# A change to a kernel

A Trainium2 kernel in Tile. Each change is traced through the code before it is run; then its result is given, and at the end why.

## The inputs

From the reference program:

~~~python
kernel_name = 'mk_metaformer_d1_conv_nchw256_00edd8'
~~~

The reference program's inputs, by name, type and shape:

~~~text
x: float32 [4, 256, 32, 32]
L0_conv_norm_w: float32 [256]
L0_conv_norm_b: float32 [256]
L0_conv_skip_scale: float32 [1]
L0_conv_m_inw: float32 [4, 256, 64]
L0_conv_m_convw: float32 [4, 128, 4]
L0_conv_m_convb: float32 [4, 128]
L0_conv_m_xpw: float32 [4, 36, 128]
L0_conv_m_dtw: float32 [4, 128, 4]
L0_conv_m_dtb: float32 [4, 128]
L0_conv_m_alog: float32 [4, 128, 16]
L0_conv_m_d: float32 [4, 128]
L0_conv_m_outw: float32 [4, 64, 128]
L0_conv_qdw_w: float32 [4, 64, 3]
L0_conv_qdw_b: float32 [4]
L0_conv_qpw_w: float32 [4, 4, 1]
L0_conv_qpw_b: float32 [4]
L0_conv_rdw_w: float32 [256, 1, 3]
L0_conv_rdw_b: float32 [256]
L0_conv_rpw_w: float32 [256, 256, 1]
L0_conv_rpw_b: float32 [256]
L0_conv_fdw_w: float32 [512, 1, 3]
L0_conv_fdw_b: float32 [512]
L0_conv_fpw_w: float32 [256, 512, 1]
L0_conv_fpw_b: float32 [256]
L0_conv_lc_w: float32 [256, 1, 3]
L0_conv_lc_b: float32 [256]
L0_conv_attn_inw: float32 [768, 256]
L0_conv_attn_inb: float32 [768]
L0_conv_attn_outw: float32 [256, 256]
L0_conv_attn_outb: float32 [256]
L0_conv_lgn_w: float32 [256]
L0_conv_lgn_b: float32 [256]
L0_conv_fc_w: float32 [256, 512]
L0_conv_fc_b: float32 [256]
L0_conv_dwc_w: float32 [256, 1, 3, 3]
L0_conv_dwc_b: float32 [256]
L0_conv_proj_w: float32 [256, 256]
L0_conv_proj_b: float32 [256]
L0_ffn_Wg: float32 [256, 8]
L0_ffn_bg: float32 [8]
L0_ffn_W1: float32 [8, 256, 1024]
L0_ffn_b1: float32 [8, 1024]
L0_ffn_W2: float32 [8, 1024, 256]
L0_ffn_b2: float32 [8, 256]
~~~

## The kernel

This version passes the check below. Parts that the changes do not touch are left out, as marked.

~~~python
from contextlib import ExitStack
import concourse.bass as bass
import concourse.tile as tile
from concourse import mybir
from concourse.bass import ds, ts
from concourse.masks import make_identity
from concourse._compat import with_exitstack
F32 = mybir.dt.float32
AF = mybir.ActivationFunctionType
ALU = mybir.AluOpType
AX = mybir.AxisListType
P = 128
C = 256
NC2 = C // P
HH = WW = 32
N = HH * WW
HALF = 512
NB, DM, DIN, DS, DTR, KC = 4, 64, 128, 16, 4, 4
NHEAD, HD = 8, 32
NE, DFF = 8, 1024
NHC = DFF // P
LEFT = KC - 1
_VECS = [
# ... lines 24 to 27 left out
    ("fdw_w", 12), ("lc_w", 6), ("dwc_w", 18), ("b1", NE * NHC),
]
_AT = {}
_ncol = 0
for _n, _k in _VECS:
    _AT[_n] = _ncol
# ... lines 34 to 41 left out
def kernel_body(ctx: ExitStack, tc: tile.TileContext, *args):
    nc = tc.nc
    B = args[0].shape[0]
    fpool = ctx.enter_context(tc.tile_pool(name="flag", bufs=1))
# ... lines 46 to 54 left out
def network(
    ctx: ExitStack,
    tc: tile.TileContext,
    x: bass.AP,
    vecs: bass.AP,
    inwT: bass.AP,
    xpwT: bass.AP,
    dtwT: bass.AP,
    moutT: bass.AP,
    qdwT: bass.AP,
    qpwT: bass.AP,
    rpwT: bass.AP,
    fpwT: bass.AP,
    wqkT: bass.AP,
    wvT: bass.AP,
    vbias: bass.AP,
    aoutT: bass.AP,
    fcT: bass.AP,
    projT: bass.AP,
    Wg: bass.AP,
    bg: bass.AP,
    W1: bass.AP,
    W2: bass.AP,
    b2: bass.AP,
    out: bass.AP,
    sums=None,
    bad=None,
):
    nc = tc.nc
# ... lines 84 to 90 stand in the diff
    XL = [dram.tile([P, NC2, N], F32, name=f"XL_{b}") for b in range(B)]
    XD = {b: dram.tile([P, NC2, N], F32, name=f"XD_{b}") for b in (2, 3) if b < B}
    V = cpool.tile([P, NCOL], F32, name="V")
    nc.scalar.dma_start(V, vecs)
    def col(name, i=0, rows=slice(0, P)):
        at = _AT[name] + i
        return V[rows, at : at + 1]
    ident = cpool.tile([P, P], F32, name="ident")
    make_identity(nc, ident)
    ones_mean = cpool.tile([P, P], F32, name="ones_mean")
    nc.gpsimd.memset(ones_mean, 1.0 / C)
    eps6 = cpool.tile([P, 1], F32, name="eps6")
    nc.gpsimd.memset(eps6, 1e-6)
    eps5 = cpool.tile([P, 1], F32, name="eps5")
    nc.gpsimd.memset(eps5, 1e-5)
    eps11 = cpool.tile([P, 1], F32, name="eps11")
    nc.gpsimd.memset(eps11, 1e-11)
    added = cpool.tile([P, 1], F32, name="added")
    nc.gpsimd.memset(added, ADDED)
# ... lines 110 to 116 stand in the diff
        name="act8", bufs=8
# ... lines 118 to 124 stand in the diff
        name="spread", bufs=4, space=bass.MemoryType.DRAM
    ) as spread:
        XN = {}
        def place_xn(b):
            xn = XN[b] = act8.tile([P, NC2, N + LEFT], F32, tag="a8", name=f"xn_{b}")
            nc.gpsimd.memset(xn[:, :, 0:LEFT], 0.0)
            for c in range(NC2):
                nc.sync.dma_start(xn[:, c, LEFT:], x[b, ts(c, P), :])
        place_xn(0)
        later = []
        def load(ap, name, eng=None):
            t = wp.tile(list(ap.shape), F32, name=name)
            if eng is None:
# ... lines 138 to 166 left out
        def later_weights():
# ... lines 168 to 175 left out
            for i in range(4):
                nc.sync.dma_start(qpwT_s[32 * i : 32 * i + NB, :], qpwT)
                if i % 2 == 0:
                    at = _AT["qdw_b"]
                    nc.sync.dma_start(qdw_b[32 * i : 32 * i + NB, :], vecs[0:NB, at : at + 1])
# ... lines 181 to 191 left out
            for i in range(4):
                at = _AT["qk_b"] + i // 2
                nc.sync.dma_start(
                    qk_b[ts(i, HD), :], vecs[ds(64 * (i % 2), HD), at : at + 8 : 2]
# ... lines 196 to 208 left out
            for m in range(NC2):
                for ci in range(NC2):
                    nc.tensor.transpose(
                        turned[:, ds(m * C + ci * P, P)], aoutT_s[:, ci, ts(m, P)], ident
                    )
            yield 1
            nc.vector.tensor_tensor(
                ob, obp[:, 0:NC2], V[:, _AT["attn_outb"] : _AT["attn_outb"] + NC2], ALU.add
# ... lines 217 to 227 left out
            nc.vector.tensor_tensor(
                prb, prp[:, 0:NC2], V[:, _AT["proj_b"] : _AT["proj_b"] + NC2], ALU.add
# ... lines 230 to 238 left out
            nc.vector.tensor_tensor(
                fcT_s, fcT_s, fcm.to_broadcast([P, 2 * NC2, C]), ALU.subtract
            )
            fbp = ps_tile("fbp")
            for c in range(NC2):
                nc.tensor.matmul(
                    fbp[:, 0:1], ones_mean, col("fc_b", c), start=(c == 0), stop=(c == NC2 - 1)
                )
            yield 1
            nc.vector.tensor_tensor(
                fcb, V[:, _AT["fc_b"] : _AT["fc_b"] + NC2], fbp[:, 0:1].to_broadcast([P, NC2]),
# ... lines 250 to 270 left out
        GD, GS = DIN // 32, DS // 4
        states = [ts(i, 32) for i in range(4)]
        quads = wp.tile([P, 32], F32, name="quads")
        nc.vector.tensor_reduce(quads, ident.rearrange("p (s g) -> p g s", s=4), AX.X, ALU.add)
        A = wp.tile([P, GD, NB, GS], F32, name="A")
# ... lines 276 to 279 left out
        al = act4.tile([P, GD, NB * DS], F32, tag="a4", name="al")
        logs = vecs[:, _AT["alog"] : _AT["alog"] + NB * DS]
# ... lines 282 to 285 left out
        def weights():
            for n in range(NB):
                diag = a2(f"diag_{n}").rearrange("p (k d) -> p k d", k=KC)
                at = _AT["convw"] + n * KC
                nc.vector.tensor_tensor(
                    diag, ident.rearrange("p (a d) -> p a d", a=1).to_broadcast([P, KC, P]),
                    V[:, at : at + KC].rearrange("p (k a) -> p k a", a=1).to_broadcast([P, KC, P]),
                    ALU.mult,
                )
                taps = ps(f"taps_{n}")
# ... lines 296 to 299 left out
                for i in range(2):
                    r = ts(i, DM)
                    nc.vector.tensor_tensor(
                        inwk[r, n], taps[r].rearrange("p (k d) -> p k d", k=KC)[:, ts(i, 2), :],
                        inuT_s[r, n].rearrange("p (a d) -> p a d", a=1).to_broadcast([DM, 2, DIN]),
                        ALU.mult,
                    )
            for n in range(NB):
                xp = ps(f"xpw_{n}")
                nc.tensor.transpose(xp[0:DTR, 0:P], xpwT_s[:, n, 0:DTR], ident)
# ... lines 310 to 312 left out
                wd = ps(f"wd_{n}")
                nc.tensor.matmul(wd[:, 0:P], xpw[:, 0:P], dtw_s[:, n, :], start=True, stop=True)
                nc.scalar.copy(wdt[:, n, :], wd[:, 0:P])
            for i, r in enumerate(states):
                nc.scalar.activation(
                    A[r].rearrange("p g n s -> p (g n s)"),
# ... lines 319 to 321 left out
                    AF.Exp,
                )
            yield 1
            nc.vector.tensor_scalar(A, A, -1.0, None, ALU.mult)
            nc.vector.tensor_scalar(skips, ident, col("skip"), None, ALU.mult)
            for n in range(NB):
                nc.vector.tensor_scalar(keeps[:, n, :], ident, col("dskip", n), None, ALU.mult)
        def ps(name):
            return psum.tile([P, HALF], F32, tag="ps", name=name)
        def a8(name, shape=(P, NC2, N)):
            return act8.tile(list(shape), F32, tag="a8", name=name)
        def a8_padded(name):
            t = act8.tile([P, NC2, N + 2], F32, tag="a8", name=name)
            nc.gpsimd.memset(t[:, :, 0:1], 0.0)
            nc.gpsimd.memset(t[:, :, N + 1 : N + 2], 0.0)
            return t
        def a4(name, shape=(P, N)):
            return act4.tile(list(shape), F32, tag="a4", name=name)
        def a2(name, rows=P):
            return act2.tile([rows, HALF], F32, tag="a2", name=name)
        def half(h):
            return ts(h, HALF)
# ... lines 344 to 348 left out
        def root(r, var, eps, scale=1.0):
            log_exp()
            nc.scalar.activation(r, var, AF.Ln, bias=eps, scale=scale)
            nc.scalar.activation(r, r, AF.Exp, scale=-0.5)
        def product(name, w, co, chunks, kept=None, at=0):
            out = ps(name)
            if kept is not None:
                nc.tensor.matmul(out, ident, kept, start=True, stop=False)
# ... lines 357 to 362 left out
        def column_mean(name, chunks):
            out = ps(name)
            for ci, chunk in enumerate(chunks):
                nc.tensor.matmul(
                    out, ones_mean, chunk, start=(ci == 0), stop=(ci == len(chunks) - 1)
# ... lines 368 to 378 left out
        def depthwise3(dst, c, src, c_src, w, wi, bias):
            nc.scalar.activation(
                dst[:, c, :], src[:, c_src, 0:N], AF.Identity, bias=bias, scale=col(w, 3 * wi)
            )
            yield 1
            for k in (1, 2):
                nc.vector.scalar_tensor_tensor(
                    dst[:, c, :], src[:, c_src, k : k + N], col(w, 3 * wi + k), dst[:, c, :],
# ... lines 387 to 389 left out
        def depthwise3_both(dst, src, w, bias):
            for k in range(3):
                for c in range(NC2):
                    if k == 0:
                        nc.vector.tensor_scalar(
                            dst[:, c, :], src[:, c, 0:N], col(w, 3 * c), col(bias, c),
                            ALU.mult, ALU.add,
                        )
                    else:
                        nc.vector.scalar_tensor_tensor(
                            dst[:, c, :], src[:, c, k : k + N], col(w, 3 * c + k), dst[:, c, :],
# ... lines 401 to 406 left out
        def first_normalised():
            xn = XN[0]
            def part(c, h):
                return xn[:, c, ds(LEFT + h * HALF, HALF)]
# ... lines 411 to 421 left out
            for h in range(2):
                root(r1[:, half(h)], var[h], eps6)
                root(r2[:, half(h)], var[h], eps11, scale=1.0 + 1e-5)
# ... lines 425 to 434 left out
        def normalised(b):
            place_xn(b)
            xn = XN[b]
            def part(c, h):
                return xn[:, c, ds(LEFT + h * HALF, HALF)]
# ... lines 440 to 448 left out
            for h in range(2):
# ... lines 450 to 457 left out
                root(r2[:, half(h)], var, eps11, scale=1.0 + 1e-5)
# ... lines 459 to 473 left out
        def own_taps(b, c, xl):
            xd = a4(f"taps_{b}_{c}")
            nc.scalar.activation(
                xd, xl, AF.Identity, bias=col("fdw_b", c), scale=col("fdw_w", 3 * c + 1)
            )
            yield 1
            for k, to, at in (
                (0, slice(1, N), slice(0, N - 1)), (2, slice(0, N - 1), slice(1, N)),
# ... lines 482 to 494 left out
        T = {}
        LEAD = 3
        NSTEP = GS * GD
        def where(n):
            return n // 2, slice((n % 2) * DM, (n % 2) * DM + DM)
        def stack_x(b, n, h):
# ... lines 501 to 503 left out
            for i in range(2):
                nc.sync.dma_start(
                    T[b, n, "xd"][ts(i, DM), half(h)],
                    XN[b][rows, c, ds(1 + 2 * i + h * HALF, HALF)],
                )
        def project_u(b, n, h):
            up = T[b, n, h, "up"] = ps(f"up_{b}_{n}_{h}")
            xd = T[b, n, "xd"]
            nc.tensor.matmul(up, inwk[:, n, 1, :], xd[:, half(h)], start=True, stop=False)
            if h == 0:
                nc.tensor.matmul(
                    up[:, 1:HALF], inwk[:, n, 0, :], xd[:, 0 : HALF - 1], start=False, stop=True
                )
            else:
                nc.tensor.matmul(
                    up, inwk[:, n, 0, :], xd[:, ds(HALF - 1, HALF)], start=False, stop=True
                )
        def project_z(b, n, h):
            c, rows = where(n)
            zp = T[b, n, h, "zp"] = ps(f"zp_{b}_{n}_{h}")
            nc.tensor.matmul(
                zp, inzT_s[rows, c, :], XN[b][rows, c, ds(LEFT + h * HALF, HALF)],
# ... lines 526 to 541 left out
        def project_dt(b, n, h):
            dtp = T[b, n, h, "dtp"] = ps(f"dtp_{b}_{n}_{h}")
# ... lines 544 to 546 left out
        def softplus(b, n, h):
            dtp = T[b, n, h, "dtp"]
            low = T[b, n, h, "low"] = a2(f"low_{b}_{n}_{h}")
            over = T[b, n, h, "over"] = a2(f"over_{b}_{n}_{h}")
            nc.scalar.activation(low, dtp, AF.Abs, bias=col("dtb", n))
            nc.scalar.activation(over, dtp, AF.Relu, bias=col("dtb", n))
            nc.scalar.activation(low, low, AF.Exp, scale=-1.0)
            nc.scalar.activation(low, low, AF.Ln, bias=one)
        def sum_dt(b, n, h, eng=nc.gpsimd):
            both = T[b, n, h, "dt"] = actd.tile([P, 2, HALF], F32, tag="dt", name=f"dt_{b}_{n}_{h}")
            eng.tensor_tensor(both[:, 0, :], T[b, n, h, "low"], T[b, n, h, "over"], ALU.add)
        def times_u(b, n, h, eng=nc.gpsimd):
            both = T[b, n, h, "dt"]
            eng.tensor_tensor(
# ... lines 561 to 571 stand in the diff
                nc.tensor.matmul(
                    cp[ts(h, 2 * DS)], xpwT_s[:, n, DTR:], T[b, n, "u"][:, half(h)],
                    start=True, stop=True,
                )
        def copy_c(b, n):
            c_rows = a2(f"c_{b}_{n}", 4 * DS)
            nc.scalar.copy(c_rows, T[b, n, "cp"][0 : 4 * DS])
            for h in range(2):
                cd = T[b, n, h, "cd"] = spread.tile(
                    [DS, HALF], F32, tag="cd", name=f"cd_{b}_{n}_{h}"
                )
                nc.sync.dma_start(cd, c_rows[ds(2 * DS * h + DS, DS), :])
        def spread_c(b, n, h, q):
            t = T[b, n, h, "cs", q] = actc.tile([P, HALF], F32, tag="cs", name=f"cs_{b}_{n}_{h}_{q}")
            for i, r in enumerate(states):
                s = 4 * q + i
                nc.sync.dma_start(t[r], T[b, n, h, "cd"][s : s + 1, :].to_broadcast([32, HALF]))
        def spread_b(b, n, h, q):
            bs = T[b, n, h, "bs", q] = ps(f"bs_{b}_{n}_{h}_{q}")
            for i, r in enumerate(states):
                s = DTR + 4 * q + i
                nc.tensor.matmul(
                    bs[r], xpwT_s[:, n, s : s + 1].to_broadcast([P, 32]),
                    T[b, n, "u"][:, half(h)], start=True, stop=True,
                )
        def decay(b, n, h, i):
# ... lines 598 to 613 stand in the diff
            hs = a2(f"hs_{b}_{n}_{h}_{i}")
            if h == 0 and i == 0:
                T[b, n, "last"] = small.tile([P, NSTEP], F32, tag="last", name=f"last_{b}_{n}", bufs=2)
            last = T[b, n, "last"][:, i : i + 1]
            nc.vector.tensor_tensor_scan(
                hs, T[b, n, h, "dA", i], dBu, 0.0 if h == 0 else last, ALU.mult, ALU.add
            )
            if h == 0:
                ends.append((last, hs[:, HALF - 1 : HALF]))
            if ends and (h == 1 or len(ends) > 2):
                nc.scalar.copy(*ends.pop(0))
            dA = T[b, n, h, "dA", i]
            nc.gpsimd.tensor_tensor(dA, hs, T[b, n, h, "cs", q], ALU.mult)
        def sums_of(b, n, h, q):
            if q == 0:
                T[b, n, h, "yp"] = ps(f"yp_{b}_{n}_{h}")
                nc.tensor.matmul(
                    T[b, n, h, "yp"], keeps[:, n, :], T[b, n, "u"][:, half(h)],
                    start=True, stop=False,
                )
            for g in range(GD):
                nc.tensor.matmul(
                    T[b, n, h, "yp"][ts(g, 32)], quads, T[b, n, h, "dA", q * GD + g],
                    start=False, stop=(q == GS - 1),
                )
        def gather(b, n, h):
            y, z = a2(f"y_{b}_{n}_{h}"), T[b, n, "z"][:, half(h)]
            nc.scalar.copy(y, T[b, n, h, "yp"])
            nc.gpsimd.tensor_tensor(z, y, z, ALU.mult)
        def project_out(b, n, h):
# ... lines 644 to 646 left out
            op = T[b, c, h, "op"] = ps(f"op_{b}_{c}_{h}")
            nc.tensor.matmul(
                op, skips, XN[b][:, c, ds(LEFT + h * HALF, HALF)], start=True, stop=False
# ... lines 650 to 655 left out
        def add_skip(b, n, h):
# ... lines 657 to 661 left out
            nc.scalar.copy(XM[b][:, c, ds(1 + h * HALF, HALF)], T[b, c, h, "op"])
        before = {
            1: [(sums_of, GS - 1)], 3: [(gather,)], 6: [(project_out,)], 8: [(add_skip,)],
        }
# ... lines 666 to 677 left out
        parts = [(b, n, h) for b in range(B) for n in range(NB) for h in range(2)]
        def first_part():
# ... lines 680 to 682 left out
            for h in range(2):
# ... lines 684 to 689 left out
                if h == 0:
# ... lines 691 to 694 left out
                    for g in range(GD):
# ... lines 696 to 707 left out
        def scan(at, i, stop):
            b, n, h = parts[at]
            q, g = divmod(i, GD)
            if g == 1 and q + 1 < GS:
                spread_b(b, n, h, q + 1)
            if at > 0:
                for what, *args in before.get(i, ()):
                    if parts[at - 1] not in finished:
                        what(*parts[at - 1], *args)
            if at + 1 < len(parts):
                for what, *args in behind.get(i, ()):
                    if what is not spread_b or not stop:
                        what(*parts[at + 1], *args)
            nb, nn = (b, n + 1) if n + 1 < NB else (b + 1, 0)
            if nb < B:
                for what, *args in group[h].get(i, ()):
                    what(nb, nn, *args)
            if g == 0 and q + 1 < GS:
                spread_c(b, n, h, q + 1)
            if g == 1 and q > 0:
                sums_of(b, n, h, q - 1)
            ahead = i + LEAD
            if ahead < NSTEP:
# ... lines 731 to 741 stand in the diff
            finished.add(part)
            sums_of(*part, GS - 1)
            yield 1
            gather(*part)
            yield 2
            project_out(*part)
            yield 1
            add_skip(*part)
            yield 1
        def resume(at):
            spread_b(*parts[at], 0)
            for i in range(LEAD):
                decay(*parts[at], i)
            inflow(*parts[at], 0)
        XM2 = {}
        def convolutions(b):
            beside = b < B - 1
            xl = XM2[b] = a8_padded(f"xl_{b}")
            nc.sync.dma_start(xl[:, :, 1 : N + 1], XL[b])
# ... lines 761 to 771 left out
            qd, qs = ps(f"qd_{b}"), a2(f"qs_{b}")
            for k in range(3):
                for i in range(4):
                    h, c = divmod(i, 2)
                    nc.tensor.matmul(
                        qd[ts(i, 32)], qdwT_s[:, ds((3 * c + k) * NB, 32)],
                        xm[:, c, ds(k + h * HALF, HALF)],
# ... lines 779 to 784 left out
            def gate(c):
                gp = []
                for h in range(2):
                    gp.append(ps(f"gp_{b}_{c}_{h}"))
# ... lines 789 to 805 left out
            def gating():
                yield from in_turn(range(NC2), gate, keep)
                for c in range(NC2):
                    nc.gpsimd.tensor_tensor(
                        xm[:, c, 1 : N + 1], gs[c], xm[:, c, 1 : N + 1], ALU.mult
# ... lines 811 to 814 left out
            def mixed(at, r):
                co, h = at
                inner = xl[:, co, ds(1 + h * HALF, HALF)]
# ... lines 818 to 823 left out
            def own(at, r):
                co, h = at
                nc.scalar.copy(xl[:, co, ds(1 + h * HALF, HALF)], r)
            side = in_turn(
                CO_H if beside else [], lambda at: product(
                    f"fx_{b}_{at[0]}_{at[1]}", fpwT_s, at[0],
                    [d[0][:, ci, half(at[1])] for ci in range(NC2)],
                    xl[:, at[0], ds(1 + at[1] * HALF, HALF)],
# ... lines 832 to 837 left out
            def residual(at, r):
                co, h = at
                inner = xm[:, co, ds(1 + h * HALF, HALF)]
# ... lines 841 to 847 left out
            gated = in_turn(
                CO_H, lambda at: product(
                    f"rp_{b}_{at[0]}_{at[1]}", rpwT_s, at[0],
                    [first[1][:, ci, half(at[1])] for ci in range(NC2)],
                    xm[:, at[0], ds(1 + at[1] * HALF, HALF)] if beside else None,
# ... lines 853 to 865 left out
            yield from in_turn(
                CO_H, lambda at: product(
# ... lines 868 to 872 left out
                    xl[:, at[0], ds(1 + at[1] * HALF, HALF)] if beside else None,
# ... lines 874 to 877 left out
        def largest(b, g, q, k):
            each = a2(f"each_{b}_{g}")[:, 0 : 8 * N // P].rearrange(
                "p (i t h) -> p i t h", i=4, h=2
            )
            for i in range(4):
                r = ts(i, HD)
                for qt in range(N // P):
                    for h in range(2):
                        sp = ps(f"sp_{b}_{g}_{i}_{qt}_{h}")
# ... lines 887 to 892 left out
            mneg = a2(f"mneg_{b}_{g}")[:, 0 : 4 * N // P].rearrange("p (i a) -> p i a", a=1)
# ... lines 894 to 896 left out
            tp = ps(f"mT_{b}_{g}")
            nc.tensor.transpose(tp[0 : 4 * N // P, 0:P], mneg.rearrange("p i a -> p (i a)"), ident)
            mT = a2(f"mT_{b}_{g}", 4 * N // P)[:, 0:P]
            nc.scalar.copy(mT, tp[0 : 4 * N // P, 0:P])
            rows = a4(f"mrow_{b}_{g}")
            for i in range(4):
                nc.sync.dma_start(
                    rows[HD * i : HD * i + 1, :].rearrange("a (t x) -> a t x", x=P),
                    mT[ts(i, N // P), :],
# ... lines 906 to 908 left out
        NK = N // P
        def prepared(b):
            xm2 = XM2[b]
            v8 = a8(f"v8_{b}").rearrange("p c (t x) -> p (c t) x", x=C)
            def values(t2):
                vp = ps(f"vp_{b}_{t2}")
# ... lines 915 to 921 left out
            yield from in_turn(
                range(NK // 2), values,
# ... lines 924 to 930 left out
            yield from in_turn(
                [(g, w, h) for g in range(2) for w in range(2) for h in range(2)],
                lambda at: product(
                    f"qkp_{b}_{at[0]}_{at[1]}_{at[2]}", wqkT_s[:, :, 2 * at[1] + at[0], :], 0,
                    [xm2[:, ci, ds(1 + at[2] * HALF, HALF)] for ci in range(NC2)],
                ),
                lambda at, r: nc.scalar.activation(
                    qk[at[0]][:, at[1], half(at[2])], r, AF.Identity,
                    bias=qk_b[:, 2 * at[1] + at[0] : 2 * at[1] + at[0] + 1],
                ),
            )
        def attention(b):
            v8, qk = QKV.pop(b)
            rows = [
                largest(b, g, qk[g][:, 0, :], qk[g][:, 1, :]) if shifted else None
                for g in range(2)
            ]
            yield 1
# ... lines 949 to 955 stand in the diff
                        sts[i], k[r, ts(kt, P)], q[r, half(h)], start=True, stop=not shifted
                    )
                    if shifted:
                        nc.tensor.matmul(
                            sts[i], ones[HD * i : HD * i + 1, :],
                            rows[g][HD * i : HD * i + 1, half(h)], start=False, stop=True,
                        )
                es = [a2(f"e_{b}_{g}_{h}_{kt}_{i}") for i in range(4)]
                for i in range(4):
                    ins = nc.scalar.activation(es[i], sts[i], AF.Exp, scale=1.0 / HD**0.5)
                T["exps"] = ins if b == B - 1 else None
                return es
            log_exp()
            ahead = logits(*steps[0])
            pairs, accs, ending = [], [None, None], []
            def sum_pair():
                kt, acc, es = pairs.pop()
                for i in range(4):
                    nc.tensor.matmul(
                        acc[ts(i, HD)], ones[:, 0:HD], es[i], start=(kt == 1), stop=(kt == NK - 1)
                    )
            def end_block(g, h, values, total):
# ... lines 978 to 980 left out
                if shifted:
                    nc.scalar.activation(low, low, AF.Exp, scale=-1.0)
                else:
                    nc.vector.tensor_reduce(sums[:, 0, at : at + 1], total, AX.X, ALU.max)
                    nc.scalar.activation(
                        low, low, AF.Exp, scale=-1.0, accum_out=sums[:, 1, at : at + 1]
                    )
                nc.vector.tensor_tensor(out, values, low, ALU.mult)
            for at, (g, h, kt) in enumerate(steps):
                es = ahead
                if pairs and (kt % 2 or at > len(steps) - 6):
                    sum_pair()
# ... lines 993 to 999 stand in the diff
                        start=(kt == 0), stop=(kt == NK - 1),
                    )
                if kt % 2 == 0:
                    first = es
                else:
                    for i in range(4):
                        nc.vector.tensor_tensor(first[i], first[i], es[i], ALU.add)
                    pairs.append((kt, accs[1], first))
                    if ending:
                        end_block(*ending.pop())
                if kt == NK - 1:
                    ending.append((g, h, *accs))
# ... lines 1012 to 1027 left out
        def inverse_deviation(name, xc, alone, quick=False):
# ... lines 1029 to 1034 left out
            if alone:
# ... lines 1036 to 1041 left out
                for h in range(2):
                    root(r[:, half(h)], var[h], eps5)
                yield 1
            elif quick:
                sq, var = [], []
                for at in range(6):
# ... lines 1048 to 1051 left out
                    if 4 <= at:
                        root(r[:, half(at - 4)], var[at - 4], eps5)
                    yield 1
            else:
                for h in range(2):
# ... lines 1057 to 1060 left out
                    root(r[:, half(h)], var, eps5)
# ... lines 1062 to 1066 left out
        def joined(b):
# ... lines 1068 to 1073 left out
            both = [xloc[:, ci, :] for ci in range(NC2)] + oT
            yield from in_turn(
                CO_H, lambda at: product(
                    f"fc_{b}_{at[0]}_{at[1]}", fcT_s, at[0],
                    [v[:, half(at[1])] for v in both],
# ... lines 1079 to 1086 left out
            for c in range(NC2):
                nc.scalar.activation(
                    xc[:, c, :], xc[:, c, :], AF.Gelu, bias=col("lgn_b", c), scale=col("lgn_w", c)
# ... lines 1090 to 1094 left out
        def around(b):
            xc = XC.pop(b)
            mv = small.tile([P, NC2, 2], F32, tag="mv", name=f"mv_{b}")
            for c in range(NC2):
                st = small.tile([P, 2, 6], F32, tag="bn", name=f"bn_{b}_{c}", bufs=2)
# ... lines 1100 to 1104 left out
            root(rs[:, :, 0:1], mv[:, :, 1:2], eps5)
# ... lines 1106 to 1126 left out
            for k in (0, 1, 2, 3, 5, 6, 7, 8):
                (to_i, at_i), (to_j, at_j) = (edge(d - 1) for d in divmod(k, 3))
# ... lines 1129 to 1181 left out
        def judged():
# ... lines 1183 to 1190 left out
            nc.tensor.matmul(any_[0:1, 0:1], ones_mean[:, 0:1], most, start=True, stop=True)
            yield 4
            nc.vector.tensor_scalar(bad, any_[0:1, 0:1], 0.0, None, ALU.is_gt)
        def tiles():
# ... lines 1195 to 1209 left out
                s = order[n][0]
                return experts.counted >= experts.image_of(s) and (s < rest or s in tables)
            def sent(n):
                return T.get(("sent", experts.image_of(order[n][0])))
            tables_of = set()
            def table(n):
                tables_of.add(n)
                s, i = order[n]
                if s < rest and i == 0:
                    tables[s] = experts.series(s, temp)
            def load(n):
                s, i = order[n]
                if n == 0:
# ... lines 1223 to 1232 stand in the diff
                s, i = order[n]
                xs[n] = act4.tile(
                    [P, len(experts.blocks(s)), experts.ROW], F32, tag="a4", name=f"xs_{n}"
                )
                experts.rows(s, i, tables[s], xs[n])
            def front(n):
                s, i = order[n]
                got[n] += experts.front(
                    n, s, i, tables[s], xs.pop(n),
                    act4.tile([P, NC2, experts.width(s)], F32, tag="a4", name=f"xT_{n}"),
                )
            def ahead(n, at):
                if experts.placed and wide not in tables:
# ... lines 1246 to 1261 left out
            for n in range(len(order)):
                while n not in got or len(got[n]) == 4:
                    ahead(n, NHC)
# ... lines 1265 to 1276 left out
                hs = [
                    act8.tile(
                        [P, NHC // pieces, experts.width(s)], F32, tag="a8", name=f"hs_{n}_{k}"
# ... lines 1280 to 1334 left out
        with tc.manual_schedule(engines=ALL):
# ... lines 1336 to 1339 left out
            for b in range(B):
                for p in range(PARTS):
                    at = b * PARTS + p
                    stop = b > 0 and p == PARTS // 2 - 1 or at == len(parts) - 1
# ... lines 1344 to 1349 left out
                    if at == len(parts) - 1:
                        start(tiles())
                    for i in range(NSTEP):
# ... lines 1353 to 1376 left out
            start(
                flagged(finish_part(len(parts) - 1), "whole", B - 1),
# ... lines 1379 to 1393 left out
            for b in range(SOON):
                experts.turn(b, a8(f"o_{b}"))
        experts.run(experts.tables, a8, a4, a2)
def queue_behind(tc, ins, other):
    tc.add_manual_dep(
        ins.ins, other.ins.name,
        mybir.DependencyInfo(mybir.DependencyClass.NoSync, mybir.DependencyReason.DATA),
        reason="order of one queue",
    )
class Experts:
    T = 256
    SERIES = (8, 8, 21, 8)
    WIDE = 3
# ... lines 1407 to 1415 stand in the diff
        NTOK = self.NTOK = B * N
        self.NTILE = max(NTOK * 2 // T + k - -(-k * (REST + 1) // T) for k in range(NE + 1))
        PITCH = self.PITCH = NTOK + T + P
        self.SPARE = NE * PITCH
        md = ctx.enter_context(
            tc.tile_pool(name="moe_dram", bufs=1, space=bass.MemoryType.DRAM)
        )
        self.XS = md.tile([self.SPARE + T + P, self.ROW], F32, name="XS")
        self.Y = md.tile([NTOK + P, C], F32, name="Y")
        m0 = self.m0 = ctx.enter_context(tc.tile_pool(name="moe0", bufs=1))
        blank = self.blank = m0.tile([P, 1, self.ROW], F32, name="blank")
        nc.gpsimd.memset(blank, 0.0)
        nc.gpsimd.iota(
# ... lines 1429 to 1436 left out
        nc.gpsimd.dma_start(Wg_s, Wg)
        bg_s = self.bg_s = m0.tile([P, NE], F32, name="bg_s")
        nc.gpsimd.dma_start(bg_s, bg.partition_broadcast(P))
        gm = psum.tile([P, HALF], F32, tag="ps", name="gm")
        for c in range(NC2):
            nc.tensor.matmul(
                gm[:, 0:NE], ones_mean, Wg_s[:, c, :], start=(c == 0), stop=(c == NC2 - 1)
# ... lines 1444 to 1458 left out
        self.before = m0.tile([P, P], F32, name="before")
# ... lines 1460 to 1477 left out
        self.apart = m0.tile([P, 1], F32, name="apart")
        self.blank_rows(self.SPARE)
    def blank_rows(self, at):
        n = self.T // P + 1
        ins = self.nc.scalar.dma_start(
            self.XS[ds(at, n * P), :].rearrange("(n p) c -> p n c", p=P),
            self.blank.to_broadcast([P, n, self.ROW]),
        )
        for other in self.sent + self.read:
            self.tc.declare_no_dep(ins.ins, other.ins, reason="no two share a row")
        self.sent.append(ins)
    def final_ends(self):
        nc, B = self.nc, self.B
# ... lines 1491 to 1503 left out
    def first_largest(self, logits, tagname, w1, eq, other=None):
# ... lines 1505 to 1509 left out
        at = w1()
# ... lines 1511 to 1520 left out
    def all_e(self, a):
        return a.to_broadcast([P, self.NT, NE])
# ... lines 1523 to 1526 left out
    def dispatch(self, b, X1, XR, root, log_exp, recent):
        nc, tc, psum, m0, NT = self.nc, self.tc, self.psum, self.m0, self.NT
        s1, s3, all_e = self.s1, self.s3, self.all_e
        def bank(name):
            return psum.tile([P, HALF], F32, tag="ps", name=name)
        mv = m0.tile([P, NT, 2], F32, tag="mv", name=f"mv_{b}")
        raw = {}
        for t2 in range(NT // 2 + 2):
# ... lines 1535 to 1539 left out
            if t2 < NT // 2:
                raw[t2] = bank(f"raw_{b}_{t2}")
                for t in range(2):
                    for c in range(NC2):
                        nc.tensor.transpose(
                            raw[t2][:, ds(t * C + c * P, P)], X1[:, c, ts(2 * t2 + t, P)],
                            self.ident,
                        )
            for t in (2 * t2 - 4, 2 * t2 - 3):
                if t >= 0:
                    st = m0.tile([P, 6], F32, tag="st", name=f"st_{b}_{t}", bufs=3)
# ... lines 1551 to 1553 left out
        nc.sync.dma_start(
            self.Y[ds(b * N, N), :].rearrange("(t p) c -> p t c", p=P), XR[:, :, 0:C]
        )
        gp = bank(f"gate_{b}")
        spare = iter(range(1, HALF // (NT * NE)))
# ... lines 1559 to 1563 left out
        def w1():
# ... lines 1565 to 1577 left out
        root(r, mv[:, :, 1:2], self.eps5)
# ... lines 1579 to 1583 left out
        nc.vector.tensor_tensor(
            lg, lg, self.bg_s.rearrange("p (a e) -> p a e", a=1).to_broadcast([P, NT, NE]),
# ... lines 1586 to 1591 left out
        m_1, oh1, at1 = self.first_largest(lg, "1", w1, eq)
# ... lines 1593 to 1595 left out
        m_2, oh2, at2 = self.first_largest(lg2, "2", w1, eq, at1)
# ... lines 1597 to 1603 left out
        W = NT * NE
# ... lines 1605 to 1607 left out
        nc.scalar.activation(ex, ex, AF.Exp)
        for t in range(NT):
            if beside:
                nc.scalar.activation(
                    XR[:, t, 0:C], XR[:, t, 0:C], AF.Identity, bias=mr[:, t, :], scale=r[:, t, :]
# ... lines 1613 to 1621 left out
        nc.gpsimd.iota(
            XR[:, :, C : C + 1], [[P, NT], [0, 1]], base=b * N, channel_multiplier=1,
# ... lines 1624 to 1652 left out
        to = m0.tile([P, 2, NT], mybir.dt.int32, tag="to", name=f"to_{b}", bufs=2)
# ... lines 1654 to 1663 left out
        apart = self.apart
        for j in range(2):
            for t in range(NT):
                nc.gpsimd.memset(apart, 0.0)
                ins = nc.gpsimd.indirect_dma_start(
                    out=self.XS[:, :],
                    out_offset=bass.IndirectOffsetOnAxis(ap=to[:, j, t : t + 1], axis=0),
                    in_=XR[:, t, :], in_offset=None,
                )
                for other in self.sent + self.read:
                    tc.declare_no_dep(ins.ins, other.ins, reason="no two share a row")
# ... lines 1675 to 1685 left out
    def blocks(self, s):
        W = self.width(s)
# ... lines 1688 to 1715 left out
    def tiles_of(self, temp, name, rows, steps):
        nc, K = self.nc, self.NTOK // self.T
        nc.vector.tensor_tensor(steps, rows.to_broadcast([P, NE, K]), steps, ALU.is_gt)
# ... lines 1719 to 1721 left out
    def table(self, temp, keep, name, n, ntile, which, done=None, kinds=NE):
# ... lines 1723 to 1731 left out
        nc.vector.tensor_tensor(past, which, ends.to_broadcast(S), ALU.is_ge)
        inside = temp(f"inside_{name}", S)
        nc.vector.tensor_tensor(inside, which, starts.to_broadcast(S), ALU.is_ge)
# ... lines 1735 to 1744 left out
        nc.vector.tensor_tensor(which, which, starts.to_broadcast(S), ALU.subtract)
        if done is not None:
            nc.vector.tensor_tensor(which, which, done.to_broadcast(S), ALU.add)
# ... lines 1748 to 1750 left out
        for k in range(0, kinds, NE):
            nc.vector.tensor_tensor(
                which[:, :, k : k + NE], which[:, :, k : k + NE],
                self.region[:, 0:1, :].to_broadcast([P, n, NE]), ALU.add,
# ... lines 1755 to 1778 left out
    def wide_series(self, temp):
        nc, s, B = self.nc, self.WIDE, self.B
# ... lines 1781 to 1789 left out
        some = temp("some", S)
# ... lines 1791 to 1805 left out
        nc.vector.tensor_tensor(fits, fits, room.to_broadcast(S), ALU.is_le)
# ... lines 1807 to 1810 left out
        table, _, ends = self.table(temp, self.kept, s, n, need, which, whole)
# ... lines 1812 to 1823 left out
    def series(self, s, temp):
        if s == self.WIDE:
            return self.wide_series(temp)
        nc, T, n = self.nc, self.T, self.SERIES[s]
        b = self.image_of(s) + 1
        before = sum(self.SERIES[:s])
        steps, which = self.numbers.pop(s)
        if s == self.WIDE - 1:
            assert before + n == self.NTILE
            both, done = (temp(f"{k}_two", [P, 1, 2 * NE]) for k in ("left", "done"))
            first, second = both[:, :, 0:NE], both[:, :, NE : 2 * NE]
# ... lines 1835 to 1840 left out
            table, _, ends = self.table(temp, self.kept, s, n, both, which, done, 2 * NE)
# ... lines 1842 to 1854 left out
        assert (before + n) * T <= 2 * N * b - NE * (T - 1)
# ... lines 1856 to 1871 left out
    def run(self, tables, a8, a4, a2):
# ... lines 1873 to 1878 left out
        def late_tile(s, i):
            j, W = f"{s}_{i}", self.width(s)
            nt, pieces = len(self.blocks(s)), 2 if s == self.WIDE else 1
            w1 = a8(f"w1_{j}")[:, :, 0:DFF]
            w2 = a8(f"w2_{j}").rearrange("p c (k x) -> p (c k) x", x=C)
            got = self.load(s, i, tables[s], [w1], [w2], a2(f"b2_{j}")[:, 0:C])
# ... lines 1885 to 1887 left out
            for _ in self.tile(
                j, s, got, [a8(f"hs_{j}_{k}", [P, NHC // pieces, W]) for k in range(pieces)],
# ... lines 1890 to 1907 left out
        nc, tc, T = self.nc, self.tc, self.width(s)
# ... lines 1909 to 1933 left out
    def load(self, s, i, table, w1, w2, b2_s):
# ... lines 1935 to 1940 left out
        W1 = self.W1[ds(e, 1)].rearrange("a (c p) f -> p (a c) f", p=P)
        W2 = self.W2[ds(e, 1)].rearrange("a (k p) c -> p (a k) c", p=P)
        if len(w1) == 1:
            nc.sync.dma_start(w1[0], W1)
        else:
            for c, v in enumerate(w1):
                nc.sync.dma_start(v, W1[:, c, :])
        for k, v in enumerate(w2):
            nc.sync.dma_start(v, W2[:, ts(k, NHC // len(w2)), :])
        nc.sync.dma_start(b2_s, self.b2[ds(e, 1), :].partition_broadcast(P))
        b1_s = self.m0.tile([P, 1, NHC], F32, tag="b1", name=f"b1_{s}_{i}", bufs=2)
        nc.sync.dma_start(b1_s, self.b1.rearrange("p (e k) -> p e k", e=NE)[:, ds(e, 1), :])
        if len(w1) == 1:
            return [lambda c, k: w1[0][:, c, ts(k, P)], lambda k: w2[0][:, k, :], b2_s, b1_s]
        half = NHC // 2
        return [
            lambda c, k: w1[c][:, ts(k, P)], lambda k: w2[k // half][:, k % half, :], b2_s, b1_s,
        ]
    def front(self, j, s, i, table, xs, xT):
        nc, psum, m0, W = self.nc, self.psum, self.m0, self.width(s)
        blocks = self.blocks(s)
        nt = len(blocks)
        expert, _ = table
        each = NC2 if NC2 * W <= HALF else 1
        for c0 in range(0, NC2, each):
            xp = psum.tile([P, HALF], F32, tag="ps", name=f"xp_{j}_{c0}")
            for t, n in blocks:
                for c in range(each):
                    nc.tensor.transpose(
                        xp[:, ds(c * W + t * P, n)], xs[0:n, t, ts(c0 + c, P)],
                        self.ident[0:n, 0:n],
# ... lines 1972 to 1975 left out
        late = m0.tile([P, 3, 1], F32, tag="late", name=f"late_{j}", bufs=2)[:, 0:nt]
        wgt = m0.tile([P, 3, 1], F32, tag="wgt", name=f"wgt_{j}", bufs=4)[:, 0:nt]
        dest = m0.tile([P, 3, 1], mybir.dt.int32, tag="dest", name=f"dest_{j}", bufs=4)[:, 0:nt]
# ... lines 1979 to 1993 left out
    def tile(self, j, s, got, hs, ys, apart=False):
        nc, psum, m0, W = self.nc, self.psum, self.m0, self.width(s)
        w1, w2, b2_s, b1_s, xT, wgt, dest = got
        blocks = self.blocks(s)
        each, piece = max(1, HALF // W), NHC // len(hs)
        def hidden(k):
            return hs[k // piece][:, k % piece, :]
        for k0 in range(0, NHC, each):
            hp = psum.tile([P, each, W], F32, tag="ps", name=f"h_{j}_{k0}")
            for i in range(each):
                for c in range(NC2):
                    nc.tensor.matmul(
                        hp[:, i, :], w1(c, k0 + i), xT[:, c, :], start=(c == 0), stop=(c == NC2 - 1)
# ... lines 2007 to 2015 left out
                ys[0:n, t, :], ys[0:n, t, :], wgt[0:n, t, :], None, ALU.mult
            )
        def add(t, n):
            if t:
                nc.gpsimd.memset(self.apart, 0.0)
            ins = nc.gpsimd.indirect_dma_start(
                out=self.Y[:, :],
                out_offset=bass.IndirectOffsetOnAxis(ap=dest[0:n, t, :], axis=0),
                in_=ys[0:n, t, :], in_offset=None, compute_op=ALU.add,
            )
            for other in added:
                self.tc.declare_no_dep(ins.ins, other.ins, reason="no two share a row")
# ... lines 2028 to 2035 stand in the diff
                    yp[ts(k % parts, n), ts(t % 2, C)], hidden(k)[:, ds(t * P, n)], w2(k),
                    start=(k < parts), stop=(k >= NHC - parts),
                )
                if k % 4 == 3:
                    yield
            if parts > 1:
                other = m0.tile([REST, C], F32, tag="other", name=f"other_{j}", bufs=1)
                nc.scalar.copy(other, yp[n:P, 0:C])
                nc.vector.tensor_tensor(other, other, b2_s[0:n], ALU.add)
                nc.vector.tensor_tensor(ys[0:n, t], yp[0:n, 0:C], other, ALU.add)
            elif apart:
                nc.vector.tensor_tensor(ys[:, t], yp[:, ts(t % 2, C)], b2_s, ALU.add)
                weigh(t, n)
                add(t, n)
            elif t % 2 or t == len(blocks) - 1:
                t0 = t - t % 2
                some = t + 1 - t0
                nc.vector.tensor_tensor(
                    ys[:, t0 : t + 1], yp[:, 0 : some * C].rearrange("p (t c) -> p t c", t=some),
                    b2_s.rearrange("p (a c) -> p a c", a=1).to_broadcast([P, some, C]), ALU.add,
                )
        if not apart:
# ... lines 2058 to 2062 left out
    def fetch(self, b, y):
        NT = self.NT
        y = self.fetched[b] = y.rearrange("p c (t x) -> p (c t) x", x=C)
        for h in range(2):
            self.nc.sync.dma_start(
                y[:, ts(h, NT // 2), :],
                self.Y[ds(b * N + h * HALF, HALF), :].rearrange("(t p) c -> p t c", p=P),
            )
    def turn(self, b, o):
        nc, NT = self.nc, self.NT
        y = self.fetched.pop(b)
        for h in range(2):
            for c in range(NC2):
                op = self.psum.tile([P, HALF], F32, tag="ps", name=f"op_{b}_{c}_{h}")
                for t in range(NT // 2):
                    nc.tensor.transpose(
                        op[:, ts(t, P)], y[:, h * (NT // 2) + t, ts(c, P)], self.ident
                    )
                if c:
                    nc.scalar.copy(o[:, c, ts(h, HALF)], op)
                else:
                    nc.vector.tensor_copy(o[:, c, ts(h, HALF)], op)
            nc.scalar.dma_start(
                self.out[b].rearrange("(c p) n -> p c n", p=P)[:, :, ts(h, HALF)],
                o[:, :, ts(h, HALF)],
            )
def _layout(inp):
# ... lines 2090 to 2119 left out
    cols.update(
# ... lines 2121 to 2125 left out
        dwc_w=taps(g["dwc_w"]), b1=g["ffn_b1"].reshape(NE * NHC, P).T,
    )
    x = g["x"]
    return {
        "x": x.reshape(x.shape[0], C, N),
        "vecs": np.concatenate([cols[k] for k, _ in _VECS], axis=1),
# ... lines 2132 to 2145 left out
        "Wg": g["ffn_Wg"].reshape(2, P, NE).transpose(1, 0, 2),
        "bg": g["ffn_bg"][None],
        "W1": g["ffn_W1"],
        "W2": g["ffn_W2"],
        "b2": g["ffn_b2"],
    }
def kernel(**inputs):
# ... lines 2153 to 2167 left out
    args.append(nc.dram_tensor("out_0_dram", (shape[0], C, N), F32, kind="ExternalOutput").ap())
# ... lines 2169 to 2172 left out
~~~

## The check

Each version is built for the chip and then run in the instruction-level simulator with its race detector on. The run must end, and the outputs must be finite and agree with the reference within bounds. A version can fail by a data race, a semaphore race, a deadlock, NaN or inf, wrong values, a read of memory that it has not written, or a refusal by the build. The simulator fills memory that was never written with NaN and refuses most reads of bytes that still belong to an earlier tile. Tile gives a tile its slot at its first write; tiles of one tag take their slots in the order in which the code first writes them, while other ready work may be reordered; a deadlock over slots is found when the kernel is built. The race detector takes semaphore waits and drains, with what follows from them, as order. Queue order serves between TensorE's matmuls and transposes, except in the row-tile case below; on another engine it does not order a compute instruction's write after an earlier compute instruction's read, whatever the distance. It also counts as data races, when nothing orders them, two engines on one PSUM bank and 32-partition quadrant, reads included; two matmuls from different row tiles of one tiling mode into one bank and quadrant; and two Pool instructions in which different Q7 cores both read or both write the same 16 partitions, the cores being counted from each operand's start partition. A wait on an engine's compute instruction covers its earlier compute instructions. Most reads of SBUF or PSUM bytes last written under another tensor's name are refused, padding included.

## Change 1, to the kernel above

~~~diff
--- before.py
+++ after.py
@@ -84,7 +84,13 @@
     shifted = sums is None
     B = x.shape[0]
     cpool = ctx.enter_context(tc.tile_pool(name="consts", bufs=1))
-    psum = ctx.enter_context(tc.tile_pool(name="psum", bufs=8, space=bass.MemoryType.PSUM))
+    psum = ctx.enter_context(tc.tile_pool(name="psum", bufs=6, space=bass.MemoryType.PSUM))
+    wide_psum = ctx.enter_context(
+        tc.tile_pool(name="psum_wide", bufs=1, space=bass.MemoryType.PSUM)
+    )
+    def two_banks(name):
+        t = wide_psum.tile([P, 2, HALF], F32, tag="two", name=name)
+        return t
     def ps_tile(name):
         return psum.tile([P, HALF], F32, tag="ps", name=name)
     dram = ctx.enter_context(tc.tile_pool(name="x1_dram", bufs=1, space=bass.MemoryType.DRAM))
@@ -110,7 +116,7 @@
     one = cpool.tile([P, 1], F32, name="one")
     nc.gpsimd.memset(one, 1.0)
     experts = Experts(
-        ctx, tc, psum, B, vecs[:, _AT["b1"] : _AT["b1"] + NE * NHC], ident, eps5, ones_mean, Wg, bg,
+        ctx, tc, psum, two_banks, B, vecs[:, _AT["b1"] : _AT["b1"] + NE * NHC], ident, eps5, ones_mean, Wg, bg,
         W1, W2, b2, out,
     )
     with tc.tile_pool(name="w_conv", bufs=1) as wp, tc.tile_pool(
@@ -118,7 +124,7 @@
     ) as act8, tc.tile_pool(name="act4", bufs=8) as act4, tc.tile_pool(
         name="act2", bufs=16
     ) as act2, tc.tile_pool(name="steps", bufs=2) as actd, tc.tile_pool(
-        name="steps4", bufs=6
+        name="steps4", bufs=3
     ) as acts, tc.tile_pool(name="rows", bufs=3) as actc, tc.tile_pool(
         name="small", bufs=1
     ) as small, tc.tile_pool(
@@ -561,11 +567,14 @@
                 both[:, 1, :], both[:, 0, :], T[b, n, "u"][:, half(h)], ALU.mult
             )
         def spread_dt(b, n, h, g):
-            t = T[b, n, h, "dts", g] = acts.tile(
-                [P, 2, HALF], F32, tag="dts", name=f"dts_{b}_{n}_{h}_{g}"
-            )
+            k, at = divmod(g, 2)
+            if at == 0:
+                T[b, n, h, "dts", k] = acts.tile(
+                    [P, 2, 2, HALF], F32, tag="dts", name=f"dts_{b}_{n}_{h}_{k}"
+                )
+            t = T[b, n, h, "dts", k]
             for r in states:
-                nc.sync.dma_start(t[r], T[b, n, h, "dt"][ts(g, 32)])
+                nc.sync.dma_start(t[r, at], T[b, n, h, "dt"][ts(g, 32)])
         def project_c(b, n):
             cp = T[b, n, "cp"] = ps(f"cp_{b}_{n}")
             for h in range(2):
@@ -598,16 +607,20 @@
             q, g = divmod(i, GD)
             dA = T[b, n, h, "dA", i] = a2(f"dA_{b}_{n}_{h}_{i}")
             nc.scalar.activation(
-                dA, T[b, n, h, "dts", g][:, 0, :], AF.Exp, scale=A[:, g, n, q : q + 1]
+                dA, T[b, n, h, "dts", g // 2][:, g % 2, 0, :], AF.Exp,
+                scale=A[:, g, n, q : q + 1],
             )
         ends = []
         def inflow(b, n, h, i):
             q, g = divmod(i, GD)
-            dBu = T[b, n, h, "bs", q] if g == GD - 1 else ps(f"dBu_{b}_{n}_{h}_{i}")
-            T[b, n, h, "dBu", i] = dBu
+            dBu = two_banks(f"dBu_{b}_{n}_{h}_{i}")
             nc.vector.tensor_tensor(
-                dBu, T[b, n, h, "dts", g][:, 1, :], T[b, n, h, "bs", q], ALU.mult
-            )
+                dBu, T[b, n, h, "dts", g // 2][:, :, 1, :],
+                T[b, n, h, "bs", q].rearrange("p (a t) -> p a t", a=1)
+                .to_broadcast([P, 2, HALF]), ALU.mult,
+            )
+            for k in range(2):
+                T[b, n, h, "dBu", i + k] = dBu[:, k, :]
         def step(b, n, h, i):
             q, g = divmod(i, GD)
             dBu = T.pop((b, n, h, "dBu", i))
@@ -731,11 +744,11 @@
                 decay(b, n, h, ahead)
             elif at + 1 < len(parts) and not stop:
                 decay(*parts[at + 1], ahead - NSTEP)
-            if i + 1 < NSTEP:
+            step(b, n, h, i)
+            if i % 2 and i + 1 < NSTEP:
                 inflow(b, n, h, i + 1)
-            elif at + 1 < len(parts) and not stop:
+            elif i % 2 and at + 1 < len(parts) and not stop:
                 inflow(*parts[at + 1], 0)
-            step(b, n, h, i)
         finished = set()
         def finish_part(at):
             part = parts[at]
@@ -949,7 +962,11 @@
             steps = [(g, h, kt) for g in range(2) for h in range(2) for kt in range(NK)]
             def logits(g, h, kt):
                 q, k = qk[g][:, 0, :], qk[g][:, 1, :]
-                sts = [ps(f"st_{b}_{g}_{h}_{kt}_{i}") for i in range(4)]
+                sts = []
+                if h and 3 <= kt < NK - 2 * g:
+                    both = two_banks(f"st_{b}_{g}_{h}_{kt}")
+                    sts = [both[:, i, :] for i in range(2)]
+                sts += [ps(f"st_{b}_{g}_{h}_{kt}_{i}") for i in range(len(sts), 4)]
                 for i in range(4):
                     r = ts(i, HD)
                     nc.tensor.matmul(
@@ -993,7 +1010,11 @@
                 if at + 1 < len(steps):
                     ahead = logits(*steps[at + 1])
                 if kt == 0:
-                    accs = [ps(f"av_{b}_{g}_{h}_{w}") for w in range(2)]
+                    if h:
+                        accs = [ps(f"av_{b}_{g}_{h}_{w}") for w in range(2)]
+                    else:
+                        both = two_banks(f"av_{b}_{g}_{h}")
+                        accs = [both[:, w, :] for w in range(2)]
                 for i in range(4):
                     nc.tensor.matmul(
                         accs[0][ts(i, HD)], v8[:, kt, ts(4 * g + i, HD)], es[i],
@@ -1223,10 +1244,14 @@
                     w1 = [a8("w1_0")[:, :, 0:DFF]]
                     w2 = [a8("w2_0").rearrange("p c (k x) -> p (c k) x", x=C)]
                 else:
-                    w = [
-                        acts.tile([P, N], F32, tag="dts", name=f"w_{n}_{k}") for k in range(3)
-                    ] + [actd.tile([P, N], F32, tag="dt", name=f"w_{n}_3")]
-                    w1, w2 = w[0:2], [v.rearrange("p (k c) -> p k c", c=C) for v in w[2:4]]
+                    def pair(k):
+                        t = acts.tile([P, 2, N], F32, tag="dts", name=f"w_{n}_{k}")
+                        return [t[:, i, :] for i in range(2)]
+                    w1 = pair(0)
+                    w2 = pair(1) if n % 2 else [
+                        actd.tile([P, N], F32, tag="dt", name=f"w_{n}_{k}") for k in (2, 3)
+                    ]
+                    w2 = [v.rearrange("p (k c) -> p k c", c=C) for v in w2]
                 b2_s = actc.tile([P, C], F32, tag="cs", name=f"b2_{n}") if n else a2("b2_0")[:, 0:C]
                 got[n] = experts.load(s, i, tables[s], w1, w2, b2_s)
             def rows(n):
@@ -1407,9 +1432,10 @@
     NT = N // P
     ROW = C + 4
     XR = [P, NT, ROW]
-    def __init__(self, ctx, tc, psum, B, b1, ident, eps5, ones_mean, Wg, bg, W1, W2, b2, out):
+    def __init__(self, ctx, tc, psum, two_banks, B, b1, ident, eps5, ones_mean, Wg, bg, W1, W2, b2, out):
         nc = self.nc = tc.nc
         self.tc, self.psum, self.b1, self.ident, self.eps5 = tc, psum, b1, ident, eps5
+        self.two_banks = two_banks
         self.W1, self.W2, self.b2, self.out = W1, W2, b2, out
         self.B = B
         T, NT = self.T, self.NT
@@ -2028,8 +2054,9 @@
             self.follow(ins, self.added, "a row may be added to by both")
             added.append(ins)
         for t, n in blocks:
-            if t % 2 == 0 or apart:
-                yp = psum.tile([P, HALF], F32, tag="ps", name=f"y_{j}_{t}")
+            if t == 0:
+                both = self.two_banks(f"y_{j}")
+            yp = both[:, t if apart else t // 2, :]
             parts = P // n
             for k in range(NHC):
                 nc.tensor.matmul(
~~~

### Trace

**Step 1. Hunks in order.**
- PSUM: pool "psum" goes from `bufs=8` to `bufs=6`. A new pool "psum_wide" (`bufs=1`, tag "two") holds `[P, 2, HALF]` F32.
- `Experts(...)` gains the argument `two_banks`.
- Pool "steps4" goes from `bufs=6` to `bufs=3`, and tag "dts" becomes `[P, 2, 2, HALF]`, one tile per two g.
- `decay` and `inflow` use new indices. `inflow` makes two dBu in one VectorE instruction into a two-bank tile.
- `scan` calls `step` first, and `inflow` only at odd i.
- `logits`: two of four score banks come from tag "two" for some kt. `accs` come from tag "two" when h is 0.
- Expert weights are packed as pairs in "dts" and singles in "dt".
- `Experts.__init__` stores `two_banks`; `tile` takes one two-bank tile per expert tile.

**Step 2. Space.** HALF is 512 F32, or 2 KiB, one bank. Six banks plus one tile of two banks make 8, the whole of PSUM. "dts" was 6 × 4 KiB = 24 KiB and is 3 × 8 KiB = 24 KiB. The weight pair `[P, 2, N]` is 2 × 4 KiB = 8 KiB, the same slot size. The "dt" singles `[P, N]` are 4 KiB, equal to `[P, 2, HALF]`. Nothing grows.

**Step 3. `spread_dt`.** GD = 128/32 = 4. g=0 gives k=0, at=0 and allocates; g=1 gives k=0, at=1 and reuses; g=2 allocates k=1; g=3 fills it. `t[r, at]` is [32, 2, 512], matching `T[b, n, h, "dt"][ts(g, 32)]`. Four state ranges cover all 128 partitions, so every half is written. `decay` reads `[:, g % 2, 0, :]`, which is dt for that g; `inflow` reads `[:, :, 1, :]`, which is dt times u for both g. The callers' dictionary is left out; ascending g is needed, since an odd g first would miss the key.

**Step 4. Can "dts" slots block the sync queue?** A part holds two tiles through all four q. The next part's k=0 takes the third slot, and its k=1 needs the current k=0. The last readers of that are decay 13 (issued at i=10) and inflow 12 (issued at i=11). Formerly g=2 of the next part needed the slot of g=0, whose last reader was also inflow 12. Now inflow 12 follows step 11, which needs cs of q=2, requested at i=4. The last cs of the part is requested at i=8. A stalled k=1 DMA placed after i=8 holds up nothing that step 11 needs; its exact place is not printed. The next part first needs k=1 in `decay` 2, issued at i=15.

**Step 5. `inflow` operands.** Output is [P, 2, 512] in PSUM, F32, over two adjacent banks. Inputs are one SBUF view and one PSUM bank read with a step of 0. The Trainium skill's PSUM page allows VectorE one PSUM tensor input and asks 4-byte writes; both hold. The one-bank limit there is on a matmul, not on VectorE. Partition start is 0 throughout. Legal.

**Step 6. Does each step find its dBu?** Before part 0, `first_part` must supply inflow 0; its lines are partly left out, but the old loop at i=0 made inflow 1, so 0 came from outside. i=0: step 0 pops key 0 (bank 0); i is even, no inflow. i=1: step 1 pops key 1 (bank 1), then inflow 2 writes keys 2 and 3. i=7: step 7, then inflow 8 with q=2, g=0. i=15: step 15, then inflow 0 of the next part unless `stop`; `resume` makes it otherwise. i+1 is always even, so both results share q, and `g // 2` is the right tile.

The one slot of "two" is refilled only after both scans in code, on one engine, so the wait points backwards. The scans read a tile that Tile releases after them, and Tile makes the semaphores for the reuse.

**Step 7. bs and the remaining banks.** `spread_b(q+1)` runs at g=1, before inflow 4q+2, so bs of q and q+1 are both live. With yp that is 3 of 6, leaving 3. Formerly at i=4q+1 there were two bs, two dBu and yp, 5 of 8, leaving 3. The margin is unchanged. bs is no longer overwritten in place and is released after inflow 4q+2.

**Step 8. Attention and tag "two".** NK=8. Block (0,0): accs in "two" from kt=0 to 7. Its `ending` is popped at kt=1 of (0,1), after the `sum_pair` of kt=7 on that same trip. The first score tile from "two" has kt=3 and is issued on the trip kt=2. So accs are read before, in code. On kt=3..7 the exps follow inside `logits`, so each next `two_banks` waits on ScalarE work already issued. Block (1,0) then takes "two" on its kt=0 trip; the last user, kt=7 of (0,1), had its exps issued earlier. Block (1,1) uses it for kt=3, 4, 5 only.

"ps" in h=1: accs 2 plus scores 4 equals 6. While accs of (0,1) still wait at (1,0) kt=0 and 1, scores have 4 banks. They fit, with exps releasing them.

Row tiles: four 32-row matmuls go to `sts[i]`, four separate banks, `both[:, 0, :]` and `both[:, 1, :]` included. No shared bank.

**Step 9. Could a scan or an expert tile want "two" while attention holds it?** That would be a cycle: an inflow queued on VectorE before `end_block` would wait for it. `stop` suppresses the prefetching decay, inflow and `spread_b`, and `resume` restarts them. After a stopped i=15 no dBu is live. For `tiles()`, started with the last part, a y tile is held across `yield`; whether a `tile` body interleaves with the last scan or the last attention rests on lines left out. The cut at `NK - 2 * g` leaves the slot free for the last two trips. This place remains open, without a printed line that makes it fail.

**Step 10. Expert y banks.** Not apart: t=0 and 1 use bank 0 in column halves, t=2 uses bank 1, index 1. Apart: index t. Would t=2 overrun? A third block has n below P, so `parts > 1` takes the first branch, which neither weighs nor adds, while the common ending is under `if not apart`. Apart therefore fits two full blocks only, indices 0 and 1. At t=1 `start` clears bits of bank 0, not the finished data of t=0. One slot makes tile j+1 wait for the evacuation of tile j, issued earlier.

**Step 11. Weights.** n=1 takes 2 "dts"; n=2 takes 1 "dts" and 2 "dt"; n=3 takes 2 "dts" again. Two consecutive loads use exactly 3 and 2. For n=1 the first pair takes the free slot, and the second waits for the last part's tile 0, at inflow 12; formerly the third single waited there too. `w1` has length 2, so `W1[:, c, :]` is [P, 1024] into [P, 1024]; `w2` views are [P, 4, 256], matching `ts(k, 4)`. Names are distinct. The constructor's argument order matches its call.

**Step 12. Weighing.** No wrong index, illegal operand or unwritten byte appears. The residual risk is a slot deadlock: hidden streams over six "ps" banks, or an expert tile meeting attention or the last scan on the single "two" slot. The riskiest new access is inflow's overwrite of both dBu banks; `step(b, n, h, i)` placed before `inflow(b, n, h, i + 1)` closes it. The forecast is a pass, with deadlock as the main alternative.

Verdict before the run: it passes the check (chance of passing: 75 in 100).

### Result

The version passed the check. It also gave the right result on a Trainium2 chip.

## Why change 1 passed

A near version deadlocked:

~~~text
DeadlockException: Deadlock detected!
Tile st_0_0_1_2_3498 (needed by I-3501, InstMatmult from kernel.py::972) is waiting for a slot of tag 'two' of pool 'psum_wide' (bufs=1); all of that tag's slots are held by av_0_0_0_3257.
If the tiles on a line above must be live at the same time, raise bufs= for their tag or give some of them another tag.
  line 2196, in kernel: with _tile.TileContext(nc) as tc:
~~~

From that version to this one:

~~~diff
--- before.py
+++ after.py
@@ -964,5 +964,5 @@
                 q, k = qk[g][:, 0, :], qk[g][:, 1, :]
                 sts = []
-                if h and 2 <= kt < NK - 2 * g:
+                if h and 3 <= kt < NK - 2 * g:
                     both = two_banks(f"st_{b}_{g}_{h}_{kt}")
                     sts = [both[:, i, :] for i in range(2)]
~~~

The tight place is the single slot of tag "two" (`bufs=1`) in attention. Blocks with `h` 0 keep both accumulators there, and blocks with `h` 1 draw score tiles from it. The accumulators outlive their block: `ending.append((g, h, *accs))` runs at kt 7, and `end_block(*ending.pop())` only on the odd trip kt 1 of the next block. On every trip `ahead = logits(*steps[at + 1])` comes earlier in the code than that call.

With `2 <= kt`, the score tile of kt 2 is requested on trip kt 1, ahead of `end_block`. The message shows this: `st_0_0_1_2` waits for tag 'two', held by `av_0_0_0`. What closes the cycle is likely ScalarE's order: the exps of those scores precede `end_block`'s `low` activation under `tc.manual_schedule(engines=ALL)`. The message names the waiting tile, the matmul that needs it, the tag and the holder, but not the rest of the cycle.

With `3 <= kt` the first such request falls on trip kt 2, after `end_block` is issued on trip kt 1, so every wait points backwards. Later, the last shared score tile of that block, kt 7, has its exps issued on trip kt 6, before the next block's accumulators take the slot.

The rule comes from the code order and the message: under a fixed engine order such as `tc.manual_schedule(engines=ALL)`, a one-slot tag's next tile must not be requested before its holder's last reader is issued when that reader stands in its engine's order behind work that needs the new tile.

The trace in hindsight. The forecast was right. Step 8 decided it: it placed the pop of `ending` on trip kt 1, the first score tile of tag "two" on trip kt 2, and concluded that "accs are read before, in code". The near version's message confirms that this one-trip margin is what matters. Step 12 ranked inflow's overwrite as the riskiest access; the near run points to the attention bound instead. Step 3's caller order, step 6's first inflow and step 9's meeting of expert tiles with attention or the last scan rested on left-out lines. The pass settles those doubts for the build and simulator, and the chip run gave the right result.

To carry over. When accumulators and prefetched score tiles come to share a one-slot tag, find the trip on which each prefetch is issued and check that it comes after the call that last reads the old accumulators.
